# A change to a kernel

A Trainium2 kernel in raw Bass. Each change is traced through the code before it is run; then its result is given, and at the end why.

## The reference

~~~python
import numpy as np
import jax
import jax.numpy as jnp
def _softmax(x, axis=-1):
    return jax.nn.softmax(x, axis=axis)
def _gelu(x):
    return jax.nn.gelu(x, approximate=True)
def _silu(x):
    return jax.nn.silu(x)
def _sigmoid(x):
    return jax.nn.sigmoid(x)
def _layernorm(x, axis=-1, eps=1e-05):
    m = jnp.mean(x, axis=axis, keepdims=True)
    v = jnp.var(x, axis=axis, keepdims=True)
    return (x - m) / jnp.sqrt(v + eps)
def _scatter_add(tgt, idx, src, axis=0):
    return tgt.at[idx].add(src)
def _segment_sum(src, seg, n):
    return jax.ops.segment_sum(src, seg, n)
kernel_name = 'mk_hybrid_d1_jaxref_r4_d95e26'
def setup_inputs(seed: int=0):
    np.random.seed(seed)
    _w = jnp.asarray
    def _L0_attn_a_setup():
        import jax, jax.numpy as jnp
        import numpy as np
        HEAD_NUM = 16
        NEG_BIG = 1000000.0
        key = jax.random.key(seed)
        ks = jax.random.split(key, 5)
        E = 256
        B, S = (1, 1024)
        x = jax.random.normal(ks[0], (B, S, E), dtype=jnp.float32)
        W1 = jax.random.normal(ks[1], (E, 3 * E), dtype=jnp.float32) * (1.0 / np.sqrt(E))
        b1 = jax.random.normal(ks[2], (3 * E,), dtype=jnp.float32) * 0.02
        Wp = jax.random.normal(ks[3], (E, E), dtype=jnp.float32) * (1.0 / np.sqrt(E))
        bp = jax.random.normal(ks[4], (E,), dtype=jnp.float32) * 0.02
        return {'x': x, 'W1': W1, 'b1': b1, 'Wp': Wp, 'bp': bp}
    _L0_attn_a_in = _L0_attn_a_setup()
    def _L0_attn_b_setup():
        import jax, jax.numpy as jnp
        import numpy as np
        B, L, D, H, W = (2, 256, 256, 16, 64)
        DH = D // H
        key = jax.random.key(seed)
        ks = jax.random.split(key, 7)
        scale = 0.02
        return {'x': jax.random.normal(ks[0], (B, L, D), dtype=jnp.float32), 'Wq': jax.random.normal(ks[1], (D, D), dtype=jnp.float32) * scale, 'Wk': jax.random.normal(ks[2], (D, D), dtype=jnp.float32) * scale, 'Wv': jax.random.normal(ks[3], (D, D), dtype=jnp.float32) * scale, 'Wo': jax.random.normal(ks[4], (D, D), dtype=jnp.float32) * scale, 'last_k_init': jax.random.normal(ks[5], (W - 1, H, DH), dtype=jnp.float32), 'last_v_init': jax.random.normal(ks[6], (W - 1, H, DH), dtype=jnp.float32)}
    _L0_attn_b_in = _L0_attn_b_setup()
    def _L0_ffn_setup():
        import jax, jax.numpy as jnp
        import numpy as np
        DIM = 256
        HIDDEN = 768
        SCALE = 1.0 / 127.0
        def _dequant(w_int, dtype):
            return w_int.astype(dtype) * jnp.asarray(SCALE, dtype)
        key = jax.random.key(seed)
        k_x, k_g, k_u, k_d = jax.random.split(key, 4)
        x = jax.random.normal(k_x, (4, 512, DIM), dtype=jnp.float32)
        w_gate = jax.random.randint(k_g, (HIDDEN, DIM), -127, 128, dtype=jnp.int32)
        w_up = jax.random.randint(k_u, (HIDDEN, DIM), -127, 128, dtype=jnp.int32)
        w_down = jax.random.randint(k_d, (DIM, HIDDEN), -127, 128, dtype=jnp.int32)
        return {'x': x, 'w_gate': w_gate, 'w_up': w_up, 'w_down': w_down}
    _L0_ffn_in = _L0_ffn_setup()
    _d = {'L0_attn_a_x': _L0_attn_a_in['x'], 'L0_attn_a_W1': _L0_attn_a_in['W1'], 'L0_attn_a_b1': _L0_attn_a_in['b1'], 'L0_attn_a_Wp': _L0_attn_a_in['Wp'], 'L0_attn_a_bp': _L0_attn_a_in['bp'], 'L0_attn_b_Wq': _L0_attn_b_in['Wq'], 'L0_attn_b_Wk': _L0_attn_b_in['Wk'], 'L0_attn_b_Wv': _L0_attn_b_in['Wv'], 'L0_attn_b_Wo': _L0_attn_b_in['Wo'], 'L0_attn_b_last_k_init': _L0_attn_b_in['last_k_init'], 'L0_attn_b_last_v_init': _L0_attn_b_in['last_v_init'], 'L0_ffn_w_gate': _L0_ffn_in['w_gate'], 'L0_ffn_w_up': _L0_ffn_in['w_up'], 'L0_ffn_w_down': _L0_ffn_in['w_down']}
    _x0 = _d['L0_attn_a_x']
    _d['L0_attn_a_x'] = jax.random.normal(jax.random.fold_in(jax.random.key(seed), 1), (4, 1024, 256), dtype=_x0.dtype)
    del _x0
    return _d
def reference(L0_attn_a_x, L0_attn_a_W1, L0_attn_a_b1, L0_attn_a_Wp, L0_attn_a_bp, L0_attn_b_Wq, L0_attn_b_Wk, L0_attn_b_Wv, L0_attn_b_Wo, L0_attn_b_last_k_init, L0_attn_b_last_v_init, L0_ffn_w_gate, L0_ffn_w_up, L0_ffn_w_down):
    def _L0_attn_a_ref(x, W1, b1, Wp, bp):
        import jax, jax.numpy as jnp
        import numpy as np
        HEAD_NUM = 16
        NEG_BIG = 1000000.0
        B, S, E = x.shape
        H = HEAD_NUM
        d = E // H
        dk = jnp.asarray(d, x.dtype) ** 0.5
        h = x @ W1 + b1
        h = jnp.swapaxes(h.reshape(B, S, H, 3 * d), 1, 2)
        q, k, v = (h[..., :d], h[..., d:2 * d], h[..., 2 * d:])
        w = jnp.einsum('bhqd,bhkd->bhqk', q, k) / dk
        mask = jnp.tril(jnp.ones((S, S), dtype=x.dtype))
        w = jax.nn.softmax(w * mask - (1.0 - mask) * NEG_BIG, axis=-1)
        a = jnp.einsum('bhqk,bhkd->bhqd', w, v)
        a = jnp.swapaxes(a, 1, 2).reshape(B, S, E)
        return a @ Wp + bp
    def _L0_attn_b_ref(x, Wq, Wk, Wv, Wo, last_k_init, last_v_init):
        import jax, jax.numpy as jnp
        import numpy as np
        B, L, D, H, W = (2, 256, 256, 16, 64)
        DH = D // H
        b, l, d = x.shape
        w1, h, dh = last_k_init.shape
        w = w1 + 1
        q = (x @ Wq.T).reshape(b, l, h, dh)
        k = (x @ Wk.T).reshape(b, l, h, dh)
        v = (x @ Wv.T).reshape(b, l, h, dh)
        last_k = jnp.broadcast_to(last_k_init[None], (b, w1, h, dh))
        last_v = jnp.broadcast_to(last_v_init[None], (b, w1, h, dh))
        k_pad = jnp.concatenate([last_k, k], axis=1)
        v_pad = jnp.concatenate([last_v, v], axis=1)
        idx = jnp.arange(l)[:, None] + jnp.arange(w)[None, :]
        k_win = k_pad[:, idx]
        v_win = v_pad[:, idx]
        scores = jnp.einsum('blhd,blwhd->blwh', q, k_win) * dh ** (-0.5)
        attn = jax.nn.softmax(scores, axis=2)
        out = jnp.einsum('blwh,blwhd->blhd', attn, v_win).reshape(b, l, d)
        return out @ Wo.T
    def _L0_ffn_ref(x, w_gate, w_up, w_down):
        import jax, jax.numpy as jnp
        import numpy as np
        DIM = 256
        HIDDEN = 768
        SCALE = 1.0 / 127.0
        def _dequant(w_int, dtype):
            return w_int.astype(dtype) * jnp.asarray(SCALE, dtype)
        wg = _dequant(w_gate, x.dtype)
        wu = _dequant(w_up, x.dtype)
        wd = _dequant(w_down, x.dtype)
        gate = jnp.einsum('bsd,hd->bsh', x, wg)
        up = jnp.einsum('bsd,hd->bsh', x, wu)
        h = jax.nn.silu(gate) * up
        return jnp.einsum('bsh,dh->bsd', h, wd)
    x = L0_attn_a_x
    x = x + _L0_attn_a_ref(_layernorm(x, axis=-1), L0_attn_a_W1, L0_attn_a_b1, L0_attn_a_Wp, L0_attn_a_bp)
    x = x + _L0_ffn_ref(_layernorm(x, axis=-1), L0_ffn_w_gate, L0_ffn_w_up, L0_ffn_w_down)
    x = x + _L0_attn_b_ref(_layernorm(x, axis=-1), L0_attn_b_Wq, L0_attn_b_Wk, L0_attn_b_Wv, L0_attn_b_Wo, L0_attn_b_last_k_init, L0_attn_b_last_v_init)
    x = x + _L0_ffn_ref(_layernorm(x, axis=-1), L0_ffn_w_gate, L0_ffn_w_up, L0_ffn_w_down)
    return x
_drawn_inputs = setup_inputs
def setup_inputs(seed=0):
    import zlib
    import numpy as np
    out = dict(_drawn_inputs(seed))
    spreads = {}
    factors = {'L0_attn_b_Wq': 52.493,
     'L0_attn_b_Wk': 64.0,
     'L0_attn_b_Wv': 64.0,
     'L0_attn_b_Wo': 50.801,
     'L0_attn_b_last_k_init': 64.0,
     'L0_attn_b_last_v_init': 64.0}
    for name, (base, spread) in spreads.items():
        noise = np.random.default_rng([zlib.crc32(name.encode()), seed]).standard_normal(out[name].shape)
        drawn = base * np.exp(spread * noise) if base else spread * noise
        out[name] = jnp.asarray(drawn.astype(out[name].dtype))
    for name, factor in factors.items():
        out[name] = (out[name] * factor).astype(out[name].dtype)
    return out
~~~

## The kernel

This version passes the check below. Parts that the changes do not touch are left out, as marked.

~~~python
from contextlib import ExitStack
import numpy as np
import concourse.bass as bass
from concourse import mybir
P = 128
B, S, E = 4, 1024, 256
HEADS, DH = 16, 16
GROUPS, HG = 4, 4
W = 64
HIDDEN = 768
NT = S // P
HALF = S // 2
KPAD = W + S + W
SP_ROWS = 6 * DH
MAX_ROWS = SP_ROWS + 2
Q_PART = (0, 1, 0, 1, 2, 0)
K_PART = (0, 0, 1, 1, 0, 2)
M_HID = HIDDEN // P
EPS = 1e-5
QSCALE = 0.25
DEQUANT = float(np.float32(1.0 / 127.0))
MASKED = -1.0e30
RING = 3
V_FIRST = 4
ALU = mybir.AluOpType
ACT = mybir.ActivationFunctionType
AX = mybir.AxisListType
# ... lines 28 to 31 left out
class Plan:
    def __init__(self, causal):
        self.causal = causal
        self.vt = NT if causal else NT + 1
        self.n_j = NT if causal else NT + 1
        self.last = (3, 7) if causal else (4, 8)
        self.opens = (0, 0) if causal else (0, 4)
        self.a_units = [u for i in range(NT) for u in self.units(i, P * (i + 1) if causal else P + W)]
        self.b_units = [u for j in range(self.n_j) for u in self.units(j, self.b_width(j))]
        self.n_a, self.n_b = len(self.a_units), len(self.b_units)
        self.b_upto = [1 + max(n for n, u in enumerate(self.b_units) if u[0] == j) for j in range(self.n_j)]
# ... lines 43 to 47 left out
        self.slot = {e: (n + 2) % RING for n, e in enumerate(self.ring)}
        self.before = {e: self.ring[n - RING] if n >= RING else None for n, e in enumerate(self.ring)}
    def units(self, tile, width):
        per = 4 if width <= 256 else 2 if width <= 512 else 1
        return [(tile, h, per, 1024 // per) for h in range(0, HG, per)]
    def a_width(self, i):
        return P * (i + 1) if self.causal else P + W
    def queries(self, j):
        if self.causal:
            return P * j, S
        return max(0, P * j - W), min(S, P * j + P)
    def b_width(self, j):
        return self.queries(j)[1] - self.queries(j)[0]
    def order(self, lead):
# ... lines 62 to 64 left out
        later = []
# ... lines 66 to 84 left out
        def flush(now, force=lambda e: False):
            nonlocal pe, dve, act
            while later:
                later.sort(key=lambda x: x[0])
                n = next((n for n, (at, e) in enumerate(later) if at <= now or force(e)), None)
                if n is None:
                    return
                at, e = later.pop(n)
                kind, g, k = e
                events.append(e)
                if kind == "T":
                    pe = max(pe, at, free[-RING]) + 0.3
                    dve = max(dve, pe) + 0.5
                    free.append(dve)
                    rows_at[g] = dve + 2.8
                elif kind == "V":
                    pe = max(pe, at) + 0.0017 * self.b_width(k)
                    if k in self.last:
                        later.append((pe + 0.2, ("C" if g < GROUPS - 1 else "D", g, self.last.index(k))))
                elif kind == "C":
                    act = max(act, at) + 0.5
                    later.append((act + 2.8, ("R", g, k)))
                elif kind == "R":
                    dve = max(dve, at) + 0.15
                    later.append((dve + 2.8, ("M", g, k)))
                elif kind == "M":
                    dve = max(dve, at) + 1.2
                    later.append((dve + 0.1, ("H", g, k)))
                elif kind == "D":
                    dve = max(dve, at) + 4.6
                    later.append((dve + 0.1, ("H", g, k)))
                elif kind == "H":
                    act = max(act, at) + 0.5
                    later.append((act + 1.5, ("K", g, k)))
                elif kind == "K" and (g, k) == (GROUPS - 1, 0):
                    for t in range(4):
                        later.append((at + 3.0 + 0.9 * t, ("O", 0, t)))
                elif kind == "O":
                    pe = max(pe, at) + 0.9
                    dve = max(dve, pe) + 1.1
        after = 2 if self.causal else 0
# ... lines 126 to 131 left out
        fill = [("P", 0, t) for t in range(V_FIRST, self.vt)]
        fill = [("Q", 1, 0)] + fill[:2] + [("Q", 1, 1)] + fill[2:]
        while a_next < GROUPS * self.n_a or b_next < GROUPS * self.n_b:
# ... lines 135 to 162 left out
            else:
                while b_next == 0 and fill:
                    early(*fill.pop(0))
                j, _, heads, _ = self.b_units[kb]
                if kb == 0 or self.b_units[kb - 1][0] != j:
                    flush(start, lambda e: e[0] == "V" and (e[1] < gb and (e[2] < self.n_j - 1 or j > 0)
                                                             or e[1] == gb and e[2] < j - 1))
                w = heads * self.b_width(j)
                pe = max(pe, free[-RING], rows_at[gb]) + 0.05 + 0.08 * heads + 0.00042 * w
                act = max(act, pe + 0.1) + 0.2 + 0.00071 * w
                free.append(act)
                events.append(("B", gb, kb))
                b_next += 1
                b_work += w / b_all
                if kb + 1 in self.b_upto:
                    later.append((act + (1.2 if self.causal else 0.1), ("V", gb, j)))
        flush(float("inf"))
        return max(pe, dve, act), events
PLANS = (Plan(True), Plan(False))
A_BASE = (0, GROUPS * PLANS[0].n_a)
B_BASE = (0, GROUPS * PLANS[0].n_b)
V_BASE = (0, GROUPS * PLANS[0].n_j)
A_ALL = A_BASE[1] + GROUPS * PLANS[1].n_a
B_ALL = B_BASE[1] + GROUPS * PLANS[1].n_b
V_ALL = V_BASE[1] + GROUPS * PLANS[1].n_j
VT = (NT, NT + 1)
VT_BASE = (0, NT)
COPIED, NORMED = 2 * GROUPS - 2, 2 * GROUPS
GU_SLOT = (0, 2, 0, 2, 1, 0, 2, 1, 0, 2, 1, 0)
def layers_kernel(nc, x, att_a, att_b, b_qk, b_v, wp_a, wp_b, b_p, w_gu, w_dn, k_init, v_init, out):
    img_qkv = [nc.dram_tensor(f"img_qkv{a}", [P, 3072], F32, kind="Internal").ap() for a in range(2)]
    img_wp = [nc.dram_tensor(f"img_wp{a}", [P, 1024], F32, kind="Internal").ap() for a in range(2)]
    img_gu = nc.dram_tensor("img_gu", [P, 6144], F32, kind="Internal").ap()
    ones_dram = nc.dram_tensor("ones_dram", [2, HEADS * KPAD], BF16, kind="Internal").ap()
    with ExitStack() as ctx:
        where = [16512]
        def region(size):
            at = where[0]
            where[0] += (size + 31) // 32 * 32
            assert where[0] <= nc.sbuf_usable_end, where[0]
            return at
        def at(name, address, shape, dt):
            return nc.alloc_sbuf_tensor_at(name, shape, dt, offset=address)
        def sb(name, shape, dt):
            n = int(np.prod(shape[1:])) * (2 if dt == BF16 else 4)
            return at(name, region(n), shape, dt)
        def sem(name):
            return ctx.enter_context(nc.semaphore(name))
        ring = ctx.enter_context(nc.psum_tensor("ring", [P, RING, 2, 512], F32))
        opsum = ctx.enter_context(nc.psum_tensor("opsum", [P, 2, 512], F32))
        X = sb("X", [P, NT, E], F32)
# ... lines 214 to 229 left out
        probs = at("probs", r_p, [P, 2, HG, S], F32)
# ... lines 231 to 239 left out
        V = sb("V", [P, NT + 1, HEADS, DH, 2], F32)
        r_w = region(16384)
        w_qkv = at("w_qkv", r_w, [P, 3072], F32R)
        on_hi = at("on_hi", r_w, [P, 2, S], F32R)
        on_lo = at("on_lo", r_w + 8192, [P, 2, S], F32R)
        w_dn_sb = sb("w_dn_sb", [P, M_HID, 512], F32R)
        r_o = region(8192)
        osb = at("osb", r_o, [P, 2, HALF], F32)
        onf = at("onf", r_o + 4096, [P, 2, HALF], F32)
        x_next = at("x_next", r_o, [P, NT, E], F32)
        ident = sb("ident", [P, P], F32)
        ident_b = sb("ident_b", [P, P], BF16)
        mask_a = [sb("mask_a0", [P, P], BF16), sb("mask_a1", [P, P + W], BF16)]
        mask_b = sb("mask_b", [P, P + W], BF16)
        peak = sb("peak", [P, 2, 32], F32)
        peak_b = sb("peak_b", [32, 2, P], BF16)
        bias_p = sb("bias_p", [P, E], F32)
        bias_qk = sb("bias_qk", [P, 4], F32)
        bias_q4 = sb("bias_q4", [P, 4], F32)
        v_pre = sb("v_pre", [W, E], F32)
        k_pre = sb("k_pre", [P, 2, 3, W], BF16)
        stats = sb("stats", [P, NT, 6], F32)
        mv = sb("mv", [P, NT, 2], F32)
        std = sb("std", [P, NT], F32)
        rstd = sb("rstd", [P, NT], F32)
        sums = sb("sums", [P, 2, 16], F32)
# ... lines 266 to 271 left out
        mask_f = at("mask_f", r_p + 4096, [P, 3, P + W], F32)
# ... lines 273 to 278 left out
        s_split = sem("weights_split")
# ... lines 280 to 301 left out
         bcast_done, on_f, on_hi_done, on_lo_done, packed0, packed1, x_bias, proj_ready, res_half, res_done,
         gu_ready, gate_done, hid_done, h_hi_done, h_lo_done, table_in) = names.values()
        stack_in = (stack0, stack1, stack2)
        sums_out = (sums_out0, sums_out1)
        rsum_back = (rsum_back0, rsum_back1)
        packed = (packed0, packed1)
        totals = {
            x_in: 16, qkv_in: 32, wp_in: 32, gu_in: 64, ones_in: 32, kpads: 2,
            stats_done: 4 * NT, aggr_done: 4 * NT, std_done: 8, rstd_done: 8, xn_done: 4 * NT,
            turned: 8, xhi_done: 8, xlo_done: 8,
            qk_ready: 16, qk_evac: 16, part_hi: 16, part_rest: 16, part_mid: 16, part_lo: 16,
            stack0: 2 * 192, stack1: 2 * 192, stack2: 2 * 192, v_ready: sum(VT), v_half: sum(VT) + 1, v_done: sum(VT),
            masked: V_BASE[1], direct: 4,
            a_ready: A_ALL, a_max: A_ALL, t_ready: 8, peak_hi: 8, peak_done: 8, peak_rows: 8 * 32,
            b_ready: B_ALL, exp_done: B_ALL, pv_done: V_ALL,
            o_copied: 12, sums_out0: 96, sums_out1: 96, rsum_done: 12, rsum_back0: 96, rsum_back1: 96,
            bcast_done: 16, on_f: 16, on_hi_done: 16, on_lo_done: 16, packed0: 256, packed1: 256, x_bias: 2,
            proj_ready: 4 * NT, res_half: 4 * NT, res_done: 4 * NT,
            gu_ready: 24, gate_done: 24, hid_done: 24, h_hi_done: 24, h_lo_done: 24, table_in: 8,
        }
        assert set(totals) == set(names.values())
        first = {x_in: 16, qkv_in: 16, stats_done: NT, aggr_done: NT, std_done: 2, rstd_done: 2, xn_done: NT,
                 turned: 2, xhi_done: 2, xlo_done: 2}
        counted = range(min(s.num for s in totals), max(s.num for s in totals) + 1)
        assert len(counted) == len(totals)
        weights = [(w_gu, 2 * 2 * HIDDEN, True), (att_a, 2 * 768, False), (att_b, 2 * 768, False),
                   (w_dn, M_HID * 256, True), (wp_a, 2 * 256, False), (wp_b, 2 * 256, False)]
        block = ctx.enter_context(nc.Block())
        def end_batch(eng, go):
            eng.sem_inc(arrived, 1)
            eng.wait_ge(go, 1)
            eng.sem_clear(go)
        def split_at(n):
            i, width = n % 2, weights[n][1]
            if n == 3:
                return (raw[n][:].rearrange("p (m c) -> p m c", m=M_HID),
                        w_dn_sb[:, :, 0:256], w_dn_sb[:, :, 256:512])
            return raw[n][:], st_hi[i][:, 0:width], st_lo[i][:, 0:width]
        def stored_before(n):
            return 64 * len([m for m in range(n % 2, n, 2) if m != 3])
        def flat(slot):
            return ring[:, slot, :, :].rearrange("p a c -> p (a c)")
        def heads_of(slot, unit, width):
            return flat(slot).rearrange("p (h c) -> p h c", c=unit[3])[:, 0:unit[2], 0:width]
        def part_of(n):
            heads, h, which = n // 4, n // 2 % 2, n % 2
            if which == 0:
                return q_part[:, heads, :, HALF * h:HALF * h + HALF]
            return k_part[:, heads, :, cols(h)]
        def proj_bank(t):
            return (ring[:, 2, 0, :], ring[:, 2, 1, :], opsum[:, 0, :])[t % 3]
        def normed(g):
            return osb if g == GROUPS - 1 else onf
        def cols(h):
            return slice(W + HALF * h, W + HALF * h + HALF)
        @block.gpsimd
        def _(pool):
            pool.memset(ident[:], 0.0).then_inc(s_pool, 1)
            pool.memset(mask_f[:], MASKED).then_inc(s_pool, 1)
            pool.wait_ge(s_pool, 1)
            pool.affine_select(out=ident[:], in_=ident[:], compare_op=ALU.not_equal, fill=1.0, base=0,
                               pattern=[[-1, P]], channel_multiplier=1).then_inc(s_pool, 1)
            pool.wait_ge(s_pool, 3)
            pool.affine_select(out=mask_f[:, 0, 0:P], in_=mask_f[:, 0, 0:P], compare_op=ALU.is_gt, fill=0.0,
                               base=0, pattern=[[1, P]], channel_multiplier=-1).then_inc(s_pool, 1)
            for n, lo in ((1, 1), (2, 0)):
                m = mask_f[:, n, :]
                pool.affine_select(out=m, in_=m, compare_op=ALU.is_gt, fill=0.0, base=lo,
                                   pattern=[[-1, P + W]], channel_multiplier=1).then_inc(s_pool, 1)
            pool.wait_ge(s_pool, 6)
            for n, lo in ((1, 1), (2, 0)):
                m = mask_f[:, n, :]
                pool.affine_select(out=m, in_=m, compare_op=ALU.is_ge, fill=MASKED, base=lo + W - 1,
                                   pattern=[[-1, P + W]], channel_multiplier=1).then_inc(s_pool, 1)
            pool.memset(ones_b[:], 1.0).then_inc(s_pool, 1)
            pool.memset(table[:], 0.0).then_inc(s_pool, 1)
# ... lines 378 to 383 left out
            def k_pads():
                pool.wait_ge(pv_done, V_BASE[1])
                pool.tensor_copy(k_part[:, :, :, 0:W], k_pre[:]).then_inc(kpads, 1)
                pool.memset(k_part[:, :, :, W + S:], 0.0).then_inc(kpads, 1)
            with pool.Fori(0, B):
                for a in range(2):
# ... lines 390 to 402 left out
                    for e in plan.events:
                        kind, g, k = e
                        if kind == "H":
                            pool.wait_ge(on_hi_done, NORMED * a + plan.nth[e] + 1)
                            o = normed(g)[:, k, :]
                            pool.tensor_tensor(o.bitcast(F32R), o, o_hi[:, k, :].bitcast(F32),
                                               ALU.subtract).then_inc(on_lo_done, 1)
                        elif a == 0 and kind == "B" and k + 1 in plan.b_upto:
                            j = plan.b_units[k][0]
                            pool.wait_ge(exp_done, g * plan.n_b + k + 1)
                            block = probs[:, (g * plan.n_j + j) % 2, :, 0:P]
                            pool.affine_select(out=block, in_=block, compare_op=ALU.is_ge, fill=0.0, base=0,
                                               pattern=[[0, HG], [1, P]],
                                               channel_multiplier=-1).then_inc(masked, 1)
                    if a == 0:
                        k_pads()
                    for k in range(12):
                        n, m = divmod(k, M_HID)
                        pool.wait_ge(h_hi_done, 12 * a + k + 1)
                        c = slice(HALF * n, HALF * n + HALF)
                        pool.tensor_tensor(h_lo[:, m, c], hid[:, k % 2, :], h_hi[:, m, c].bitcast(F32),
                                           ALU.subtract).then_inc(h_lo_done, 1)
                end_batch(pool, go_on["pool"])
        @block.vector
        def _(dve):
            def stats_of(n, t):
                src = x_next if n == 3 else X
                if n < 3:
                    dve.wait_ge(res_done, NT * n + t + 1)
                dve.bn_stats(stats[:, t, :], src[:, t, :]).then_inc(stats_done, 1)
                dve.wait_ge(stats_done, NT * (n % 4) + t + 1)
                dve.bn_aggr(mv[:, t, :], stats[:, t, :]).then_inc(aggr_done, 1)
            def scale(n, h, base):
                src = x_next if n == 3 else X
                dve.wait_ge(std_done, 2 * base + h + 1)
                dve.reciprocal(rstd[:, 4 * h:4 * h + 4], std[:, 4 * h:4 * h + 4]).then_inc(rstd_done, 1)
                dve.wait_ge(rstd_done, 2 * base + h + 1)
                if 2 * base + h:
                    dve.wait_ge(turned, 2 * base + h)
                for t in range(4 * h, 4 * h + 4):
                    dve.tensor_scalar(xn[:, t % 4, :], src[:, t, :], mv[:, t, 0:1], rstd[:, t:t + 1],
                                      ALU.subtract, ALU.mult).then_inc(xn_done, 1)
            def second_part(h, base):
                dve.wait_ge(xhi_done, 2 * base + h + 1)
                dve.tensor_tensor(xt_lo[:, :, cols(h)], ring[:, h, :, :], xt_hi[:, :, cols(h)].bitcast(F32),
                                  ALU.subtract).then_inc(xlo_done, 1)
            def residual(n, t, psum):
                dve.wait_ge(proj_ready, NT * n + t + 1)
                dve.tensor_tensor(X[:, t, :], X[:, t, :], psum[:, 0:E], ALU.add).then_inc(res_half, 1)
                dve.wait_ge(res_half, NT * n + t + 1)
                dve.tensor_tensor(X[:, t, :], X[:, t, :], psum[:, E:2 * E], ALU.add).then_inc(res_done, 1)
            def value(a, t):
                dve.wait_ge(v_half, VT_BASE[a] + a + t + 1)
                rows = slice(W if a == 1 and t == 0 else 0, P)
                dve.tensor_tensor(V[rows, t, :, :, 0], V[rows, t, :, :, 0],
                                  opsum[rows, t % 2, E:2 * E].rearrange("p (h d) -> p h d", d=DH),
                                  ALU.add).then_inc(v_done, 1)
            def parts(a, n):
                dve.wait_ge(part_hi, 8 * a + n + 1)
                if n >= 4:
                    dve.wait_ge(part_lo, 8 * a + n - 3)
                part = part_of(n)
                dve.tensor_tensor(rest[:, n % 4, :], t32[:, n % 2, :], part[:, 0, :],
                                  ALU.subtract).then_inc(part_rest, 1)
                dve.wait_ge(part_rest, 8 * a + n + 1)
                dve.tensor_copy(part[:, 1, :], rest[:, n % 4, :]).then_inc(part_mid, 1)
# ... lines 469 to 563 left out
            def stats_first():
                dve.wait_ge(x_in, 16)
                for t in range(NT):
                    dve.bn_stats(stats[:, t, :], x_next[:, t, :]).then_inc(stats_done, 1)
                    dve.wait_ge(stats_done, t + 1)
                    dve.bn_aggr(mv[:, t, :], stats[:, t, :]).then_inc(aggr_done, 1)
            stats_first()
            for n, (_, _, ints) in enumerate(weights):
                dve.wait_ge(s_raw[n], 16)
                if ints:
                    dve.tensor_copy(raw[n][:], raw_i[n][:]).then_inc(s_split, 1)
                else:
                    dve.engine_nop().then_inc(s_split, 1)
                src, hi, lo = split_at(n)
                dve.wait_ge(s_first, n + 1)
                if n >= 2:
                    dve.wait_ge(s_img[n % 2], stored_before(n))
                    dve.wait_ge(s_wide, 1)
                dve.tensor_tensor(lo, src, hi.bitcast(F32), ALU.subtract).then_inc(s_split, 1)
                if n == 0:
                    scale(3, 0, 0)
# ... lines 585 to 590 left out
                    second_part(1, 0)
            dve.wait_ge(s_wide, 1)
            dve.tensor_reduce(second[:, 0:1], opsum[:, 0, 0:P], AX.X, ALU.max).then_inc(s_wide, 1)
            dve.wait_ge(s_wide, 3)
            dve.tensor_reduce(second[0:1, 1:2], opsum[0:1, 1, 0:P], AX.X, ALU.max).then_inc(s_wide, 1)
            dve.wait_ge(s_wide, 4)
            dve.tensor_scalar(wide[:], second[0:1, 1:2], 0.0, None, ALU.is_gt).then_inc(s_wide, 1)
            dve.wait_ge(s_wide, 5)
            dve.wait_ge(s_pool, 15)
            dve.tensor_copy(ident_b[:], ident[:]).then_inc(s_split, 1)
            dve.tensor_copy(mask_a[0][:], mask_f[:, 0, 0:P]).then_inc(s_split, 1)
            dve.tensor_copy(mask_a[1][:], mask_f[:, 1, :]).then_inc(s_split, 1)
            dve.tensor_copy(mask_b[:], mask_f[:, 2, :]).then_inc(s_split, 1)
            for m in range(4):
                dve.tensor_scalar(bias_q4[:, m:m + 1], bias_qk[:, m:m + 1], (QSCALE, 1.0)[m % 2], None,
                                  ALU.mult).then_inc(s_split, 1)
            done = 2 * len(weights) + 8
            dve.tensor_copy(k_pre[:, :, 0, :], k_raw[:]).then_inc(s_split, 1)
            for n in range(2):
                dve.wait_ge(s_split, done + 1)
                src = k_raw[:] if n == 0 else k_res[:, :, 0, :]
                dve.tensor_tensor(k_res[:, :, n, :], src, k_pre[:, :, n, :], ALU.subtract).then_inc(s_split, 1)
                dve.wait_ge(s_split, done + 2)
                dve.tensor_copy(k_pre[:, :, n + 1, :], k_res[:, :, n, :]).then_inc(s_split, 1)
                done += 2
            dve.wait_ge(s_split, done + 1)
            dve.wait_ge(s_bias, 2)
            dve.tensor_tensor(bias_p[:], bias_p[:], ring[:, 2, 0, 0:E], ALU.add).then_inc(s_bias, 1)
            dve.wait_ge(s_bias, 3)
            for i in range(2):
                dve.wait_ge(s_img[i], 64 * (3, 2)[i])
            dve.wait_ge(s_ones, 32)
            dve.engine_nop().then_inc(s_dve, 1)
            end_batch(dve, go_on["dve"])
            with dve.Fori(0, B):
# ... lines 626 to 630 left out
        def _(act):
            def first_of_weights(n):
                act.wait_ge(s_raw[n], 16)
                act.wait_ge(s_split, 2 * n + 1)
                if n >= 2:
                    act.wait_ge(s_img[n % 2], stored_before(n))
                src, hi, _ = split_at(n)
                act.activation(hi, src, ACT.Copy).then_inc(s_first, 1)
            def root(h, base):
                act.wait_ge(aggr_done, NT * base + 4 * h + 4)
                act.activation(std[:, 4 * h:4 * h + 4], mv[:, 4 * h:4 * h + 4, 1], ACT.Sqrt,
                               bias=EPS).then_inc(std_done, 1)
            def first_of_turned(h, base):
                act.wait_ge(turned, 2 * base + h + 1)
                act.activation(xt_hi[:, :, cols(h)], ring[:, h, :, :], ACT.Copy).then_inc(xhi_done, 1)
            def load_table(function, n):
                act.activation(table[:, n:n + 1], table[:, 8:9], function).then_inc(table_in, 1)
            def value(a, t):
                act.wait_ge(v_ready, VT_BASE[a] + t + 1)
                rows = slice(W if a == 1 and t == 0 else 0, P)
                if a == 1 and t == 0:
                    act.activation(V[0:W, 0, :, :, 0], v_pre[:].rearrange("p (h d) -> p h d", d=DH),
                                   ACT.Copy).then_inc(v_half, 1)
                act.activation(V[rows, t, :, :, 0],
                               opsum[rows, t % 2, 0:E].rearrange("p (h d) -> p h d", d=DH),
                               ACT.Copy).then_inc(v_half, 1)
# ... lines 657 to 714 left out
                def first_part(k):
                    n, m = divmod(k, M_HID)
                    act.wait_ge(hid_done, 12 * a + k + 1)
                    act.activation(h_hi[:, m, HALF * n:HALF * n + HALF], hid[:, k % 2, :],
                                   ACT.Copy).then_inc(h_hi_done, 1)
# ... lines 720 to 749 left out
        def _(pe):
            def turn(h, base):
                for tt in range(4):
                    pe.wait_ge(xn_done, NT * base + 4 * h + tt + 1)
                    for k in range(2):
                        last = pe.transpose(ring[:, h, k, P * tt:P * tt + P], xn[:, tt, P * k:P * k + P],
                                            ident[:])
                last.then_inc(turned, 1)
# ... lines 758 to 771 left out
            def value(a, t):
                c = P * t + (W if a == 0 else 0)
                if t >= 2:
                    pe.wait_ge(v_done, VT_BASE[a] + t - 1)
                dst = opsum[:, t % 2, :]
                for k in range(2):
                    wv = w_qkv[:, 2048 + 512 * k:2048 + 512 * k + 512]
                    pe.matmul(dst, xt_hi[:, k, c:c + P], wv, start=(k == 0), stop=False)
                    last = pe.matmul(dst[:, 0:E], xt_lo[:, k, c:c + P], wv[:, 0:E], start=False, stop=(k == 1))
                last.then_inc(v_ready, 1)
            def project(a, t):
# ... lines 783 to 789 left out
                for k in range(2):
                    pe.matmul(dst, on_hi[:, k, P * t:P * t + P], wp_sb[:, k, :], start=(k == 0), stop=False)
                    last = pe.matmul(dst[:, 0:E], on_lo[:, k, P * t:P * t + P], wp_sb[:, k, 0:E],
                                     start=False, stop=(k == 1))
                last.then_inc(proj_ready, 1)
            def attention(a):
                plan = PLANS[a]
# ... lines 797 to 800 left out
                def slot_free(e):
                    if plan.before[e]:
                        kind, g, k = plan.before[e]
                        if kind == "Q":
                            pe.wait_ge(qk_evac, 8 * a + 4 * g + 2 * k + 2)
                        else:
                            s, base, per = released[kind]
                            pe.wait_ge(s, base + g * per + k + 1)
                def masks(slot, unit, width, mask):
                    _, _, heads, per = unit
                    w = mask.shape[-1]
                    together = 2 if per == 256 else 1
                    for n in range(0, heads, together):
                        dst = flat(slot)[:, per * n:per * (n + together)]
                        dst = dst.rearrange("p (h c) -> p h c", h=together)[:, :, width - w:width]
                        last = pe.matmul(dst, ident_b[:], mask[:, None, :].to_broadcast([P, together, w]),
                                         start=False, stop=True, skip_group_check=True)
                    return last
                for e in plan.events:
# ... lines 820 to 829 left out
                    elif kind == "A":
# ... lines 831 to 840 left out
                        for n in range(heads):
                            q = q_st[0:SP_ROWS, HG * g + h0 + n, P * i:P * i + P]
                            for c in range(0, w, 512):
                                d = min(512, w - c)
                                pe.matmul(flat(plan.slot[e])[:, per * n + c:per * n + c + d], q,
                                          k_st[0:SP_ROWS, HG * g + h0 + n, first_key + c:first_key + c + d],
                                          start=(per * n % 512 == 0), stop=False, skip_group_check=True)
                        masks(plan.slot[e], unit, w, mask_a[a][:]).then_inc(a_ready, 1)
                    elif kind == "T":
                        slot_free(e)
# ... lines 851 to 853 left out
                    elif kind == "B":
# ... lines 855 to 857 left out
                                pe.wait_ge(ones_in, 16 * (a + 1))
                        slot_free(e)
                        j, h0, heads, per = unit = plan.b_units[k]
                        q0, q1 = plan.queries(j)
                        w = q1 - q0
                        first_key = P * j + (W if a == 0 else 0)
                        for n in range(heads):
                            kk = k_st[:, HG * g + h0 + n, first_key:first_key + P]
                            for c in range(0, w, 512):
                                d = min(512, w - c)
                                last = pe.matmul(flat(plan.slot[e])[:, per * n + c:per * n + c + d], kk,
                                                 q_st[:, HG * g + h0 + n, q0 + c:q0 + c + d],
                                                 start=(per * n % 512 == 0), stop=(a == 0),
                                                 skip_group_check=True)
                        if a == 1:
                            first = q0 - (P * j - W)
                            last = masks(plan.slot[e], unit, w, mask_b[:, first:first + w])
                        last.then_inc(b_ready, 1)
                    elif kind == "V":
                        jj = g * plan.n_j + k
                        if a == 0:
                            pe.wait_ge(masked, jj + 1)
                        else:
                            pe.wait_ge(exp_done, B_BASE[a] + g * plan.n_b + plan.b_upto[k])
                        if k == 0 and g == 0:
                            pe.wait_ge(v_done, VT_BASE[a] + VT[a])
                            if a == 1:
                                pe.wait_ge(v_half, VT_BASE[a] + 1)
                        q0, q1 = plan.queries(k)
                        for bank in range(2):
                            c0, c1 = max(q0, 512 * bank), min(q1, 512 * bank + 512)
                            if c0 >= c1:
                                continue
                            opens, closes = k == plan.opens[bank], k == plan.last[bank]
                            if opens and g > 0:
                                pe.wait_ge(o_copied, COPIED * a + 2 * (g - 1) + bank + 1)
                            for h in range(HG):
                                last = pe.matmul(opsum[32 * h:32 * h + 32, bank, c0 - 512 * bank:c1 - 512 * bank],
                                                 V[:, k, HG * g + h, :, :].rearrange("p d o -> p (d o)"),
                                                 probs[:, jj % 2, h, c0 - q0:c1 - q0],
                                                 start=opens, stop=closes, skip_group_check=True)
                        last.then_inc(pv_done, 1)
                    elif kind == "O":
                        project(a, k)
# ... lines 902 to 905 left out
            def ffn(a, wide_weights):
                n = 2 * a + 1
                def gate_up(k):
# ... lines 909 to 917 left out
                    for u in range(2):
                        dst = ring[:, GU_SLOT[k], u, :]
                        f = HIDDEN * u + P * m
                        for kk in range(2):
# ... lines 922 to 925 left out
                            if wide_weights:
                                last = pe.matmul(dst, lo, xt_hi[:, kk, cols(h)], start=False, stop=(kk == 1))
                    last.then_inc(gu_ready, 1)
                def down(t):
                    pe.wait_ge(h_lo_done, 12 * a + M_HID * (t // 4 + 1))
                    if t >= 2:
                        pe.wait_ge(res_done, NT * n + t - 1)
                    dst = opsum[:, t % 2, :]
                    for m in range(M_HID):
                        pe.matmul(dst, h_hi[:, m, P * t:P * t + P], w_dn_sb[:, m, :], start=(m == 0), stop=False)
                        last = pe.matmul(dst[:, 0:E], h_lo[:, m, P * t:P * t + P], w_dn_sb[:, m, 0:E],
                                         start=False, stop=(m == M_HID - 1))
                    last.then_inc(proj_ready, 1)
                pe.wait_ge(gu_in, 32 * (a + 1))
                for k in range(12):
# ... lines 941 to 954 left out
            for h in range(2):
                turn(h, 0)
            pe.wait_ge(s_split, 2)
            for k in range(4 * HIDDEN // P):
                lo = st_lo[0][:, P * k:P * k + P]
# ... lines 960 to 981 left out
        def _(sp):
            x_rows = x.rearrange("b (t p) e -> b p t e", p=P)
            out_rows = out.rearrange("b (t p) e -> b p t e", p=P)
            def load(n):
                src, _, ints = weights[n]
                sp.dma_start((raw_i if ints else raw)[n][:], src).then_inc(s_raw[n], 16)
# ... lines 988 to 996 left out
            def store(n):
                i = n % 2
                sp.wait_ge(s_split, 2 * n + 2)
                hi, lo = st_hi[i][:].bitcast(F32), st_lo[i][:].bitcast(F32)
                if n in (1, 2):
# ... lines 1002 to 1023 left out
            def load_qkv(a):
                sp.dma_start(w_qkv[:].bitcast(F32), img_qkv[a]).then_inc(qkv_in, 16)
# ... lines 1026 to 1035 left out
            def next_batch(reached):
                for s, n in reached.items():
                    sp.wait_ge(s, n)
                sp.wait_ge(arrived, 4)
                sp.sem_clear(counted)
                sp.sem_clear(arrived)
                for go in go_on.values():
                    sp.sem_inc(go, 1)
            def load_gu(a, part, groups):
                sp.wait_ge(b_ready, B_BASE[a] + groups * PLANS[a].n_b)
                sp.dma_start(w_gu_sb[:, part, :, :].rearrange("p k c -> p (k c)").bitcast(F32),
                             img_gu[:, 3072 * part:3072 * part + 3072]).then_inc(gu_in, 16)
            def attention(a):
# ... lines 1049 to 1051 left out
                sp.dma_start(k_st[SP_ROWS:MAX_ROWS, :, :].rearrange("p h c -> p (h c)"),
                             ones_dram).then_inc(ones_in, 16)
                if a == 1:
                    sp.wait_ge(kpads, 2)
                def stack(which, heads, half, part):
                    n = 8 * a + 4 * heads + 2 * (1 if half is None else half) + which
                    sp.wait_ge((part_hi, part_mid, part_lo)[part], n + 1)
                    lo, hi = (0, S) if half is None else (HALF * half, HALF * half + HALF)
                    at_heads = slice(8 * heads, 8 * heads + 8)
                    for blk in range(6):
                        if (Q_PART, K_PART)[which][blk] != part:
                            continue
                        rows = slice(DH * blk, DH * blk + DH)
                        if which == 0:
                            dst, src = q_st[rows, at_heads, lo:hi], q_part[:, heads, part, lo:hi]
                        else:
                            c = slice(W + lo - (W if a == 1 and lo == 0 else 0),
                                      W + hi + (W if a == 1 and hi == S else 0))
                            dst, src = k_st[rows, at_heads, c], k_part[:, heads, part, c]
                        sp.dma_start(dst, src).then_inc(stack_in[2 if heads else half], 16)
                for heads, half in ((0, 0), (0, 1), (1, None)):
                    for which, part in ((0, 0), (0, 1), (1, 0), (0, 2), (1, 1), (1, 2)):
                        stack(which, heads, half, part)
                sp.dma_start(wp_sb[:].rearrange("p g c -> p (g c)").bitcast(F32), img_wp[a]).then_inc(wp_in, 16)
                for e in plan.events:
# ... lines 1077 to 1125 left out
def kernel(L0_attn_a_x, L0_attn_a_W1, L0_attn_a_b1, L0_attn_a_Wp, L0_attn_a_bp, L0_attn_b_Wq, L0_attn_b_Wk,
# ... lines 1127 to 1130 left out
    def halves(w):
        w = np.asarray(w).reshape(-1, 2, 8, DH).transpose(0, 1, 3, 2)
        return w.reshape(w.shape[0], 2, P)
    def rows(w):
        w = np.asarray(w)
        return np.ascontiguousarray(w.reshape(-1, P, w.shape[1]).transpose(1, 0, 2).reshape(P, -1))
    def qkv(q, k, v):
        q, k = halves(q), halves(k)
        qk = np.stack([q, k], axis=2).reshape(q.shape[0], 4 * P)
        return rows(np.concatenate([qk, np.asarray(v)], axis=1))
    w1 = np.asarray(L0_attn_a_W1).reshape(E, HEADS, 3, DH)
    b1 = np.asarray(L0_attn_a_b1).reshape(1, HEADS, 3, DH)
    q1, k1, v1 = (w1[:, :, i].reshape(E, E) for i in range(3))
# ... lines 1144 to 1164 left out
    for name, a in data.items():
        a = np.ascontiguousarray(a)
        arrays[f"in_{name}"] = a
        args.append(nc.dram_tensor(f"in_{name}", a.shape, mybir.dt.from_np(a.dtype), kind="ExternalInput").ap())
    args.append(nc.dram_tensor("y", (B, S, E), F32, kind="ExternalOutput").ap())
# ... lines 1170 to 1173 left out
~~~

## The check

Each version is built for the chip and then run in the instruction-level simulator with its race detector on. The run must end, and the outputs must be finite and agree with the reference within bounds. A version can fail by a data race, a semaphore race, a deadlock, NaN or inf, wrong values, a read of memory that it has not written, or a refusal by the build. The simulator fills memory that was never written with NaN and refuses most reads of bytes that still belong to an earlier tile.

## Change 1, to the kernel above

~~~diff
--- before.py
+++ after.py
@@ -175,7 +175,7 @@
                 b_next += 1
                 b_work += w / b_all
                 if kb + 1 in self.b_upto:
-                    later.append((act + (1.2 if self.causal else 0.1), ("V", gb, j)))
+                    later.append((act + (1.2 if self.causal else 1.8), ("V", gb, j)))
         flush(float("inf"))
         return max(pe, dve, act), events
 PLANS = (Plan(True), Plan(False))
@@ -250,7 +250,6 @@
         ident = sb("ident", [P, P], F32)
         ident_b = sb("ident_b", [P, P], BF16)
         mask_a = [sb("mask_a0", [P, P], BF16), sb("mask_a1", [P, P + W], BF16)]
-        mask_b = sb("mask_b", [P, P + W], BF16)
         peak = sb("peak", [P, 2, 32], F32)
         peak_b = sb("peak_b", [32, 2, P], BF16)
         bias_p = sb("bias_p", [P, E], F32)
@@ -311,7 +310,7 @@
             turned: 8, xhi_done: 8, xlo_done: 8,
             qk_ready: 16, qk_evac: 16, part_hi: 16, part_rest: 16, part_mid: 16, part_lo: 16,
             stack0: 2 * 192, stack1: 2 * 192, stack2: 2 * 192, v_ready: sum(VT), v_half: sum(VT) + 1, v_done: sum(VT),
-            masked: V_BASE[1], direct: 4,
+            masked: V_BASE[1] + 2 * GROUPS * PLANS[1].n_j, direct: 4,
             a_ready: A_ALL, a_max: A_ALL, t_ready: 8, peak_hi: 8, peak_done: 8, peak_rows: 8 * 32,
             b_ready: B_ALL, exp_done: B_ALL, pv_done: V_ALL,
             o_copied: 12, sums_out0: 96, sums_out1: 96, rsum_done: 12, rsum_back0: 96, rsum_back1: 96,
@@ -414,6 +413,25 @@
                             pool.affine_select(out=block, in_=block, compare_op=ALU.is_ge, fill=0.0, base=0,
                                                pattern=[[0, HG], [1, P]],
                                                channel_multiplier=-1).then_inc(masked, 1)
+                        elif a == 1 and kind == "B" and k + 1 in plan.b_upto:
+                            j = plan.b_units[k][0]
+                            q0, q1 = plan.queries(j)
+                            first = q0 - (P * j - W)
+                            pool.wait_ge(exp_done, B_BASE[1] + g * plan.n_b + k + 1)
+                            slot = probs[:, (g * plan.n_j + j) % 2, :, :]
+                            n = min(q1 - q0, P - first)
+                            pool.affine_select(out=slot[:, :, 0:n], in_=slot[:, :, 0:n], compare_op=ALU.is_ge,
+                                               fill=0.0, base=first, pattern=[[0, HG], [1, n]],
+                                               channel_multiplier=-1).then_inc(masked, 1)
+                            c = max(0, W - first)
+                            n = q1 - q0 - c
+                            if n > 0:
+                                pool.affine_select(out=slot[:, :, c:c + n], in_=slot[:, :, c:c + n],
+                                                   compare_op=ALU.is_ge, fill=0.0, base=W - 1 - first - c,
+                                                   pattern=[[0, HG], [-1, n]],
+                                                   channel_multiplier=1).then_inc(masked, 1)
+                            else:
+                                pool.engine_nop().then_inc(masked, 1)
                     if a == 0:
                         k_pads()
                     for k in range(12):
@@ -600,11 +618,10 @@
             dve.tensor_copy(ident_b[:], ident[:]).then_inc(s_split, 1)
             dve.tensor_copy(mask_a[0][:], mask_f[:, 0, 0:P]).then_inc(s_split, 1)
             dve.tensor_copy(mask_a[1][:], mask_f[:, 1, :]).then_inc(s_split, 1)
-            dve.tensor_copy(mask_b[:], mask_f[:, 2, :]).then_inc(s_split, 1)
             for m in range(4):
                 dve.tensor_scalar(bias_q4[:, m:m + 1], bias_qk[:, m:m + 1], (QSCALE, 1.0)[m % 2], None,
                                   ALU.mult).then_inc(s_split, 1)
-            done = 2 * len(weights) + 8
+            done = 2 * len(weights) + 7
             dve.tensor_copy(k_pre[:, :, 0, :], k_raw[:]).then_inc(s_split, 1)
             for n in range(2):
                 dve.wait_ge(s_split, done + 1)
@@ -867,18 +884,15 @@
                                 d = min(512, w - c)
                                 last = pe.matmul(flat(plan.slot[e])[:, per * n + c:per * n + c + d], kk,
                                                  q_st[:, HG * g + h0 + n, q0 + c:q0 + c + d],
-                                                 start=(per * n % 512 == 0), stop=(a == 0),
+                                                 start=(per * n % 512 == 0), stop=True,
                                                  skip_group_check=True)
-                        if a == 1:
-                            first = q0 - (P * j - W)
-                            last = masks(plan.slot[e], unit, w, mask_b[:, first:first + w])
                         last.then_inc(b_ready, 1)
                     elif kind == "V":
                         jj = g * plan.n_j + k
                         if a == 0:
                             pe.wait_ge(masked, jj + 1)
                         else:
-                            pe.wait_ge(exp_done, B_BASE[a] + g * plan.n_b + plan.b_upto[k])
+                            pe.wait_ge(masked, V_BASE[1] + 2 * (jj + 1))
                         if k == 0 and g == 0:
                             pe.wait_ge(v_done, VT_BASE[a] + VT[a])
                             if a == 1:
~~~

### Trace

1. The diff, hunk by hunk.
   - `order`: the delay before a ("V", gb, j) event in the non-causal plan goes from 0.1 to 1.8. This affects event order only.
   - SBUF: `mask_b` is removed ([P, 192] BF16).
   - `totals`: `masked` becomes `V_BASE[1] + 2 * GROUPS * PLANS[1].n_j`.
   - Pool, a == 1: two `affine_select` per key tile on `probs[:, jj % 2]`, each incrementing `masked`. Where the second would be empty, an `engine_nop` increments instead.
   - DVE: the `mask_b` copy is removed and `done` starts one lower.
   - PE "B": the mask matmuls are gone and the score matmul closes with `stop=True`.
   - PE "V", a == 1: waits on `masked` instead of `exp_done`.

2. `masked` arithmetic. `PLANS[0].n_j` = 8, so `V_BASE[1]` = 32. `PLANS[1].n_j` = 9, so the total is 32 + 2·4·9 = 104. Layer a gives one increment per key tile, 4·8 = 32. Layer b has widths 128, 192 ... 192, 64, all at most 256, so each j is one unit of four heads and `n_b` = 9. Every "B" event meets `k + 1 in plan.b_upto`, so there are 36 events with two increments each, 72. PE waits for 34 on jj = 0, 52 on jj = 9 and 104 on jj = 35. The counts agree.

3. `s_split` arithmetic. Six weights give 12, `ident_b` 13, the two `mask_a` copies 15, and four `bias_q4` 19. The new `done` is 12 + 7 = 19. The `k_pre` copy makes 20, and `dve.wait_ge(s_split, done + 1)` asks for 20. The loop then moves on by two per trip as before. Every printed wait outside this chain is at most 14 (`2 * n + 2` with small n). Counts in left-out lines cannot be checked. No printed line still reads `mask_b`.

4. Is the window right? The old `mask_f[:, 2, :]` marks a key p against column r as open where p <= r <= p + 63.
   - j = 0: `queries` gives 0..128, `first` = 64. The first select covers n = min(128, 64) = 64 columns with 64 + i − p >= 0, which is r >= p. The second has c = 0, n = 128, base = 63 − 64 = −1, so p − 1 − i >= 0, which is r <= p + 63.
   - j = 4: q0 = 448, q1 = 640, `first` = 0. The first select covers columns 0..127 and the second c = 64, n = 128, base = −1: with r = 64 + i that is r <= p + 63.
   - j = 8: q0 = 960, q1 = 1024, `first` = 0, so the first covers 64 columns. c = 64 and n = 0, so the nop branch runs.
   Columns left out by the first select have r >= 128 > p, and those left out by the second have r <= 63. The final set of kept elements is exact.

5. Does the Pool wait reach the right exp? `B_BASE[1] + g * plan.n_b + k + 1` names this very unit. The PE waits for both selects before reading `probs[:, jj % 2]`. The wait that guards the next exp into that slot is in left-out ACT lines. If it is on `pv_done`, it still follows the selects, because PV now follows them.

6. Can the new Pool work close a cycle? Pool walks `plan.events` in the list's order; the "H" branch waits on `on_hi_done` and the new branch on its own event's exp. PE's "V" comes later in the list than its "B", because `later.append` follows `events.append(("B", gb, kb))`. The forced flush before a new j releases V of the same group with index below j − 1, as before, whatever the delay is. No backward wait shows in the printed lines.

7. Legality: probs is F32 in SBUF, and the two-level pattern [[0, HG], [1, n]] has the shape layer a uses. The second select has `[-1, n]` with multiplier 1, the form used on `mask_f`. The slices stay within S columns. PSUM is untouched by Pool, and SBUF shrinks.

8. What does exp now see? The -1e30 term is gone from layer b, so a key outside the window is exponentiated against whatever peak row `q_st` carries. With weights scaled by 52 to 64 such a score may exceed the window's peak by more than 88, which gives +inf in `probs`. Does it reach the PV matmul? The selects replace those elements with 0.0 as a choice rather than a product, and the select is exact by step 4. So outputs need not be touched, though inf on the way is possible. The peak computation is partly unseen.

9. The two selects as neighbours on Pool. For j = 4 the first reads and writes `slot[:, :, 0:128]`, and the second reads and writes `slot[:, :, 64:192]`. Columns 64..127 of all four heads belong to both. For j = 0 columns 0..63 do. The second reads elements the first writes, and writes them again. What stands between them? The first ends with `.then_inc(masked, 1)`, then come only Python assignments `c` and `n`. No `pool.wait_ge(masked, ...)` follows.

10. Does issue order on Pool suffice? The Trainium skill's GPSIMD page says that completion gates whatever waits on the instruction's semaphore and does not hold back the next Pool instruction; a core begins the next when its share is done. Its stated stale read concerns partitions of a different core, and here each core stays on its own partitions, so silicon may well come out right. But no semaphore order exists between the write and the read. The kernel itself orders exactly this pattern elsewhere: two selects on `mask_f[:, n, :]` have `pool.wait_ge(s_pool, 6)` between them, and the memset of `ident` has `pool.wait_ge(s_pool, 1)` before its select. Those pairs also keep to the same partitions. The new pair is the in-place chain without that wait.

11. Weighing. Counts, window geometry, `done` and event order all hold. The remaining concerns are the overlap of steps 9 and 10, present in eight of nine key tiles of each group, and the unmasked exp of step 8. The overlap has no ordering edge on any schedule and lies in what a race detector examines. The inf would be overwritten before use. The forecast is a data race between the two Pool selects on the shared columns of `probs`, with a lesser possibility that an infinite exp is reported earlier, or that same-engine order is accepted and the version passes.

Verdict before the run: it fails with a data race (chance of passing: 30 in 100).

### Result

The version produced NaN or inf.

~~~text
NonfiniteError: dt.float32@ring_set+1024:[[3072, 128], [256, 4], [1, 128]]_acted has 3876 nonfinite elements, 5.914306640625%
~~~

## Why change 1 failed

Another version passed the same check. Against the failing version (the hunks that bear on the fault; 3 others are left out):

~~~diff
--- before.py
+++ after.py
@@ -250,6 +250,7 @@
         ident = sb("ident", [P, P], F32)
         ident_b = sb("ident_b", [P, P], BF16)
         mask_a = [sb("mask_a0", [P, P], BF16), sb("mask_a1", [P, P + W], BF16)]
+        mask_b = sb("mask_b", [P, P + W], BF16)
         peak = sb("peak", [P, 2, 32], F32)
         peak_b = sb("peak_b", [32, 2, P], BF16)
         bias_p = sb("bias_p", [P, E], F32)
@@ -413,25 +414,6 @@
                             pool.affine_select(out=block, in_=block, compare_op=ALU.is_ge, fill=0.0, base=0,
                                                pattern=[[0, HG], [1, P]],
                                                channel_multiplier=-1).then_inc(masked, 1)
-                        elif a == 1 and kind == "B" and k + 1 in plan.b_upto:
-                            j = plan.b_units[k][0]
-                            q0, q1 = plan.queries(j)
-                            first = q0 - (P * j - W)
-                            pool.wait_ge(exp_done, B_BASE[1] + g * plan.n_b + k + 1)
-                            slot = probs[:, (g * plan.n_j + j) % 2, :, :]
-                            n = min(q1 - q0, P - first)
-                            pool.affine_select(out=slot[:, :, 0:n], in_=slot[:, :, 0:n], compare_op=ALU.is_ge,
-                                               fill=0.0, base=first, pattern=[[0, HG], [1, n]],
-                                               channel_multiplier=-1).then_inc(masked, 1)
-                            c = max(0, W - first)
-                            n = q1 - q0 - c
-                            if n > 0:
-                                pool.affine_select(out=slot[:, :, c:c + n], in_=slot[:, :, c:c + n],
-                                                   compare_op=ALU.is_ge, fill=0.0, base=W - 1 - first - c,
-                                                   pattern=[[0, HG], [-1, n]],
-                                                   channel_multiplier=1).then_inc(masked, 1)
-                            else:
-                                pool.engine_nop().then_inc(masked, 1)
                     if a == 0:
                         k_pads()
                     for k in range(12):
@@ -618,10 +600,11 @@
             dve.tensor_copy(ident_b[:], ident[:]).then_inc(s_split, 1)
             dve.tensor_copy(mask_a[0][:], mask_f[:, 0, 0:P]).then_inc(s_split, 1)
             dve.tensor_copy(mask_a[1][:], mask_f[:, 1, :]).then_inc(s_split, 1)
+            dve.tensor_copy(mask_b[:], mask_f[:, 2, :]).then_inc(s_split, 1)
             for m in range(4):
                 dve.tensor_scalar(bias_q4[:, m:m + 1], bias_qk[:, m:m + 1], (QSCALE, 1.0)[m % 2], None,
                                   ALU.mult).then_inc(s_split, 1)
-            done = 2 * len(weights) + 7
+            done = 2 * len(weights) + 8
             dve.tensor_copy(k_pre[:, :, 0, :], k_raw[:]).then_inc(s_split, 1)
             for n in range(2):
                 dve.wait_ge(s_split, done + 1)
@@ -884,15 +867,18 @@
                                 d = min(512, w - c)
                                 last = pe.matmul(flat(plan.slot[e])[:, per * n + c:per * n + c + d], kk,
                                                  q_st[:, HG * g + h0 + n, q0 + c:q0 + c + d],
-                                                 start=(per * n % 512 == 0), stop=True,
+                                                 start=(per * n % 512 == 0), stop=(a == 0),
                                                  skip_group_check=True)
+                        if a == 1:
+                            first = q0 - (P * j - W)
+                            last = masks(plan.slot[e], unit, w, mask_b[:, first:first + w])
                         last.then_inc(b_ready, 1)
                     elif kind == "V":
                         jj = g * plan.n_j + k
                         if a == 0:
                             pe.wait_ge(masked, jj + 1)
                         else:
-                            pe.wait_ge(masked, V_BASE[1] + 2 * (jj + 1))
+                            pe.wait_ge(exp_done, B_BASE[a] + g * plan.n_b + plan.b_upto[k])
                         if k == 0 and g == 0:
                             pe.wait_ge(v_done, VT_BASE[a] + VT[a])
                             if a == 1:
~~~

The rule is in the code and the message: layer b's scores now enter exp unmasked, and the simulator refuses a nonfinite activation result. The failing version removed `last = masks(plan.slot[e], unit, w, mask_b[:, first:first + w])`, which added `MASKED = -1.0e30` in PSUM, and moved the masking after exp, into two Pool selects.

The message's shape is [128, 4, 128], 65536 elements, of which 3876 is 5.914%. Likely this is layer b's j = 0 unit (width 128, four heads). There 8256 + 2016 = 10272 pairs per head are outside the window, 41088 in all. `setup_inputs` scales Wq by 52.493 and Wk by 64, so q and k have spreads near 17 and 20 and scores near 344. Keys from `last_k_init`, also scaled by 64, give about 1075. The peak comes from A units masked by `mask_a`, so it covers only the window; an outside score can exceed it by hundreds, and fp32 exp overflows above about 88.

The repair's `mask_b` allocation, copy and `masks` call put the -1e30 back, so exp returns 0. That is a cure. For a chip the case is unclear: the selects choose 0.0 by index, which would likely discard an infinity.

The trace in hindsight. Step 8 reached the cause and let it go: "So outputs need not be touched, though inf on the way is possible." The check fails a nonfinite value on the way, so masking afterwards could not help. The size was left at "may exceed"; multiplying `0.02 * 52.493` and `0.02 * 64.0` by the spread of a 256-term sum gives scores of several hundred, which makes overflow all but certain.

Step 11 then ranked the Pool overlap of steps 9 and 10 first. That pair runs only after the exp that failed, so no run shows whether the detector objects. Both selects start at partition 0 and give each core the same partitions, so the cross-core hazard of the skill page does not apply. The passing version lacks the pair altogether. Step 3's bound of 14 is loose: `2 * n + 2` reaches 12.

Layer a also masks after exp, in the passing kernel. Its `W1` carries no such factor, so its scores stay small.

To carry over. When a mask moves from before exp to after it, estimate the masked-out scores against the subtracted peak using the input scales. If the peak covers only the kept scores, exp can overflow even though the later select discards the result.
